# A change to a kernel

A Trainium2 kernel in raw Bass. Each change is traced through the code before it is run; then its result is given, and at the end why.

## The inputs

From the reference program:

~~~python
kernel_name = 'mk_prb_d1_jaxref_r8_dca872'
_drawn_inputs = setup_inputs
def setup_inputs(seed: int=0):
    np.random.seed(seed)
    _w = jnp.asarray
    def _L0_attn_setup():
        import jax, jax.numpy as jnp
        import numpy as np
        EMB = 128
        HEADS = 16
        HEAD_SIZE = EMB // HEADS
        B, T = (2, 256)
        key = jax.random.key(seed)
        k1, k2, k3 = jax.random.split(key, 3)
        x = jax.random.normal(k1, (B, T, EMB), dtype=jnp.float32)
        w_qkv = jax.random.normal(k2, (EMB, 3 * EMB), dtype=jnp.float32) * EMB ** (-0.5)
        w_proj = jax.random.normal(k3, (EMB, EMB), dtype=jnp.float32) * EMB ** (-0.5)
        b_proj = jnp.zeros((EMB,), dtype=jnp.float32)
        return {'x': x, 'w_qkv': w_qkv, 'w_proj': w_proj, 'b_proj': b_proj}
    _L0_attn_in = _L0_attn_setup()
    def _L0_ffn_setup():
        import jax, jax.numpy as jnp
        import numpy as np
        HIDDEN = 128
        INTER = 512
        N_EXPERTS = 8
        TOP_K = 2
        INIT_STD = 0.02
        key = jax.random.key(seed)
        ks = jax.random.split(key, 6)
        x = jax.random.normal(ks[0], (2, 128, HIDDEN), dtype=jnp.float32)
        Wg = jax.random.normal(ks[1], (N_EXPERTS, HIDDEN), dtype=jnp.float32) * INIT_STD
        W1 = jax.random.normal(ks[2], (N_EXPERTS, HIDDEN, INTER), dtype=jnp.float32) * INIT_STD
        b1 = jnp.zeros((N_EXPERTS, INTER), dtype=jnp.float32)
        W2 = jax.random.normal(ks[3], (N_EXPERTS, INTER, HIDDEN), dtype=jnp.float32) * INIT_STD
        b2 = jnp.zeros((N_EXPERTS, HIDDEN), dtype=jnp.float32)
        return {'x': x, 'Wg': Wg, 'W1': W1, 'b1': b1, 'W2': W2, 'b2': b2}
    _L0_ffn_in = _L0_ffn_setup()
    _d = {'L0_attn_x': _L0_attn_in['x'], 'L0_attn_w_qkv': _L0_attn_in['w_qkv'], 'L0_attn_w_proj': _L0_attn_in['w_proj'], 'L0_attn_b_proj': _L0_attn_in['b_proj'], 'L0_ffn_Wg': _L0_ffn_in['Wg'], 'L0_ffn_W1': _L0_ffn_in['W1'], 'L0_ffn_b1': _L0_ffn_in['b1'], 'L0_ffn_W2': _L0_ffn_in['W2'], 'L0_ffn_b2': _L0_ffn_in['b2']}
    _x0 = _d['L0_attn_x']
    _d['L0_attn_x'] = jax.random.normal(jax.random.fold_in(jax.random.key(seed), 1), (4, 1024, 128), dtype=_x0.dtype)
    del _x0
    return _d
def setup_inputs(seed=0):
    import zlib
    import numpy as np
    out = dict(_drawn_inputs(seed))
    spreads = {'L0_attn_b_proj': (0.0, 0.1), 'L0_ffn_b1': (0.0, 0.483), 'L0_ffn_b2': (0.0, 0.1)}
    factors = {}
    for name, (base, spread) in spreads.items():
        noise = np.random.default_rng([zlib.crc32(name.encode()), seed]).standard_normal(out[name].shape)
        drawn = base * np.exp(spread * noise) if base else spread * noise
        out[name] = jnp.asarray(drawn.astype(out[name].dtype))
    for name, factor in factors.items():
        out[name] = (out[name] * factor).astype(out[name].dtype)
    return out
~~~

## The kernel

This version passes the check below. Parts that the changes do not touch are left out, as marked.

~~~python
from contextlib import ExitStack
import concourse.bass as bass
import numpy as np
from concourse import mybir
F32 = mybir.dt.float32
F32R = mybir.dt.float32r
BF16 = mybir.dt.bfloat16
I32 = mybir.dt.int32
ACT = mybir.ActivationFunctionType
ALU = mybir.AluOpType
AX = mybir.AxisListType
B, T, C = 4, 1024, 128
TOK = B * T
P = 128
NT = TOK // P
TPB = T // P
H, D = 16, 8
HG = 4
G4 = H // HG
UNITS = B * G4
E, I = 8, 512
CH = I // P
W = 512
EPS = 1e-5
SCALE = float(D) ** -0.5
LOW = -3.0e38
MASKED = -1.0e30
BK = 256
TOPK = 2
NBLK = (TOPK * TOK - E) // BK + E
GB = 4
FILL = 384
SLOTS = NBLK * BK
XW = C + 1
SPARE = 6
BACK = TOPK * TOK + SPARE * P
THR = TOK // BK
VD = D + 1
VPAD = 32
K_ID, K_MASK, K_U, K_ONE = 0, P, P + W, 2 * P + W
K_RANK = 3 * P + W
K_THR = K_RANK + E
K_LOWER = K_THR + THR
K_BLK = K_LOWER + E * E
K_DEST = K_BLK + NBLK
CONSTS = K_DEST + TOPK * NT + SPARE
SUB = []
for c_, j_ in ((0, 0), (1, 0), (1, 4)):
    if c_ and not j_:
        SUB += [(1, [(j, W, W, 0)]) for j in range(4)]
    else:
        SUB += [(c_, [(j_, P * j_, W, 0)]), (c_, [(j_ + 1, P * j_ + P, 3 * P, 0), (j_ + 3, P * j_ + 3 * P, P, 3 * P)]),
                (c_, [(j_ + 2, P * j_ + 2 * P, 2 * P, 0)])]
NS = len(SUB)
COLS = [sum(x[2] for x in pieces) for c, pieces in SUB]
DIAG = [s for s, (c, pieces) in enumerate(SUB) if pieces[0][1] == P * pieces[0][0]]
SECOND = 3
MAXES = [[(0, 0, P, 0), (2, 0, 3 * P, 0)], [(3, 0, W, 0)], [(1, 0, 2 * P, 0), (5, W, 2 * P, 0)]] + \
        [[(i, 0, W, 1)] for i in range(4, TPB)] + [[(4, W, P, 0), (6, W, 3 * P, 0)], [(7, W, W, 0)]]
NM = HG * len(MAXES)
HALF_M = HG * 3
EARLY_M = 18
FFN_UNIT = list(range(3, UNITS - 1))
GROUP_OF = {u: f for f, u in enumerate(FFN_UNIT)}
NGRP = len(FFN_UNIT)
FIRST = [NBLK * f // NGRP for f in range(NGRP + 1)]
VG_TILES = [[TPB * b + t for t in x] for b in range(B) for x in ((0, 1, 2), (3, 4, 5), (6, 7))]
NORM_TILES = [range(0, 4), range(4, 8)] + [range(TPB * b, TPB * b + TPB) for b in range(1, B)]
PIECES = 13
CLEAR_FROM, CLEAR_UNTIL = (1, 0), (3, SECOND)
SCATTER_FROM, SCATTER_STEPS = 9, 20
VECTOR_NORMS = 3
BESIDE_M = 3
ROUTE = 12
def scatters_in(n, s):
    return CLEAR_FROM <= (n, s) < CLEAR_UNTIL
def blocks_of(f):
    return range(FIRST[f], FIRST[f + 1])
def uses(f, i):
    return sum(FIRST[g + 1] - FIRST[g] > i for g in range(f + 1))
def user_before(f, i):
    for g in range(f - 1, -1, -1):
        if FIRST[g + 1] - FIRST[g] > i:
            return g, FIRST[g] + i
    return None
def sent(lane, f):
    return len(range(lane, BK // P * FIRST[f], SPARE))
def half_of(f, i):
    return [b for b in blocks_of(f) if (b - FIRST[f]) // 2 == i]
def maxima():
    return [("max", n, m) for n in range(UNITS) for m in range(NM)]
def with_negations(group):
    return list(group) + [("negate", x[1], int(x[2] == NM - 1)) for x in group if x[2] in (HALF_M - 1, NM - 1)]
def setup_parts():
    parts = [("stats", 0), ("stats", 1), ("weights",), ("norm", 0), ("norm", 1), ("warm", -1, -3, 11)]
    parts += [("xt", 0), ("warm", -1, -2, 3), ("xt", 1)]
    parts += [("qk", 0, j, c) for c in range(2) for j in range(2)]
    parts += [("relay", 0)] + [("fetch", e) for e in range(E)] + [("relay", 1)]
    parts += [("vg", 0), ("stats", 2), ("vg", 1), ("vg", 2), ("stats", 3), ("norm", 2), ("norm", 3)]
    parts.append(("warm", -1, 0, 6))
    early = maxima()[:EARLY_M]
    for i, x in enumerate(early):
        parts.extend(AHEAD.get(i, []))
        parts.extend(with_negations([x]))
        if i + 1 == HALF_M + 1:
            parts.append(("rows", 0, 0))
    parts.extend(AHEAD[EARLY_M])
    return parts
AHEAD = {0: [("xt", 2)], 2: [("xt", 3)], 4: [("stats", 4), ("norm", 4), ("vg", 3)], 6: [("vg", 4)], 7: [("vg", 5)],
         8: [("xt", 4)], 10: [("xt", 5)], 12: [("vg", 6)], 13: [("vg", 7)], 14: [("vg", 8)], 16: [("xt", 6)],
         EARLY_M: [("xt", 7), ("vg", 9), ("vg", 10), ("vg", 11)]}
BESIDE = {
    (0, 0): [("relay", 2), ("w1", 0), ("clear", 0), ("clear", 1)],
    (0, 1): [("route", 0), ("route", 1), ("w1", 1), ("clear", 2), ("clear", 3)],
    (0, 2): [("route", 2), ("route", 3), ("w1", 2), ("w1_out", 0), ("clear", 4), ("clear", 5)],
    (0, 3): [("route", 4), ("gate",), ("prefix",), ("w1", 3), ("w1_out", 1), ("clear", 6), ("clear", 7)],
    (0, 4): [("route", 5), ("route", 6), ("w1_out", 2), ("clear", 8), ("clear", 9)],
    (0, 5): [("route", 7), ("route", 8), ("w1_out", 3), ("clear", 10), ("clear", 11)],
    (0, 6): [("route", 9), ("route", 10), ("w1", 4), ("clear", 12)],
    (0, 7): [("route", 11), ("w1", 5), ("w1_out", 4)],
    (0, 8): [("w1", 6), ("w1_out", 5)],
    (0, 9): [("w1", 7), ("w1_out", 6)],
    (1, 0): [("w1_out", 7), ("bias_out",)],
}
def row_phase(n, s, maxima):
    low, high = [x for x in maxima if x[2] % HG < 2], [x for x in maxima if x[2] % HG >= 2]
    first = [(low, 1), (high, 0)] if len(low) >= len(high) else [(high, 0), (low, 1)]
    parts = []
    for beside, half in first:
        parts += beside[:1] + [("scores", n, s, half)] + beside[1:]
    return parts
def counts(n):
    if n in GROUP_OF and GROUP_OF[n] > 0:
        rest = NM - BESIDE_M * len(blocks_of(GROUP_OF[n]))
        return [rest * (i + 1) // NS - rest * i // NS for i in range(NS)]
    first = [9, 9] if n == 0 else [5, 4]
    rest = 0 if n == UNITS - 1 else 27 - (BESIDE_M * len(blocks_of(0)) if n == FFN_UNIT[0] else 0)
    return first + [rest * (i + 1) // 8 - rest * i // 8 for i in range(8)]
def unit_parts(n, stream):
    parts, f, nf = [], GROUP_OF.get(n), GROUP_OF.get(n + 1)
    late_rows = []
    def take(count):
        group = with_negations([next(stream) for _ in range(count)])
        late_rows.extend(("rows",) + x[1:] for x in group if x[0] == "negate")
        return group
    def late_values():
        if n > 0:
            parts.extend([("values", n - 1, NS - 1), ("evacuate", n - 1, 1)])
    if n >= 1 and n + 2 < UNITS:
        parts.append(("relay", n + 2))
    if f:
        for b in blocks_of(f):
            parts.append(("hidden", f, b))
            if b - FIRST[f] == 1:
                late_values()
            parts.extend(take(BESIDE_M))
        if f + 1 < NGRP:
            parts.append(("load_up", f + 1))
    subs = [(b, u) for b in blocks_of(f) for u in range(BK // P)] if f is not None else []
    step_of = [6, 6, 7, 7, 8, 8] if f == 0 else list(range(2, 8)) if len(subs) == 6 else list(range(1, 9))
    for s in range(NS):
        due, late_rows[:] = list(late_rows), []
        group = take(counts(n)[s])
        parts.append(("step", n, s))
        only = [x for x in group if x[0] == "max"]
        parts.extend(row_phase(n, s, only[:4]))
        parts.extend(x for x in group if x not in only[:4])
        if s == 0 and not f:
            late_values()
        if nf and s in (8, 9):
            parts.append(("rows_in", nf, s - 8))
        if s > 0:
            parts.append(("values", n, s - 1))
        parts.extend(due)
        parts.extend(BESIDE.get((n, s), []))
        if s == 1 and n > 0:
            parts.append(("turn", n - 1, 1))
        parts.extend(("send", f) + x for x, at in zip(subs, step_of) if at == s - 1)
        parts.extend(("down", f) + x for x, at in zip(subs, step_of) if at == s)
        if s == SECOND:
            parts.append(("evacuate", n, 0))
        if s == 3 and n % G4 == 0 and n > 0:
            parts.append(("columns", n // G4 - 1, 1))
        if s == 5:
            parts.append(("turn", n, 0))
        if s in (4, 6) and (n == 6 or (n % G4 == 0 and n > G4)):
            parts.append(("project", 0 if n == 6 else n // G4 - 1, s // 2 - 2))
        if s in (2, 3, 4, 5) and n % G4 == 1 and n // G4 + 1 < B:
            parts.append(("qk", n // G4 + 1, s % 2, s // 2 - 1))
        if s == 7 and n % G4 == G4 - 1:
            parts.append(("columns", n // G4, 0))
        if s == NS - 1 and n == UNITS - 1:
            parts.append(("project", B - 1, 0))
        if (n, s) in ((2, 3), (2, 7)):
            parts.append(("load_up", 0) if s == 3 else ("load_down", 0))
        if f == 0 and s == 2:
            parts.append(("load_rows", 0))
        if f == 0 and s in (3, 5, 7, 8):
            parts.append(("reload", (3, 5, 7, 8).index(s)))
        if f == 0 and s in (4, 5):
            parts.append(("rows_in", 0, s - 4))
        if f == 0 and s == 5:
            for b in blocks_of(0):
                parts.append(("hidden", 0, b))
                parts.extend(take(BESIDE_M))
            parts.append(("load_up", 1))
        if s == (9 if f == 0 else 8) and f is not None and f + 1 < NGRP:
            parts.append(("load_down", f + 1))
        if nf and s == 6:
            parts.append(("load_rows", nf))
        step = NS * n + s - SCATTER_FROM
        if 0 <= step < SCATTER_STEPS:
            parts.extend([("scatter", 0, 0)] * (TOPK * NT * (step + 1) // SCATTER_STEPS - TOPK * NT * step // SCATTER_STEPS))
        if n == UNITS - 1 and s in (0, 2):
            parts.extend(("fetch_back", b) for b in range(B) if (b > 0) == (s > 0))
        if n == UNITS - 1 and s in (2, 4, 6, 8):
            b = (2, 4, 6, 8).index(s)
            parts.append(("combine", b))
            if b < B - 1:
                parts.append(("store", b, 0))
    parts.extend(late_rows)
    return parts
def aim(n, s):
    if (n, s) == (0, 0):
        return 0
    return 2900 if n in GROUP_OF else 3300 if n == UNITS - 1 else 4000
def array_use(part):
    what = part[0]
    if what == "scores":
        return COLS[part[2]] // 2
    if what == "values":
        return 4 * COLS[part[2]]
    if what == "max":
        return W // 4
    return {"turn": 1024, "xt": 1024, "columns": 1024, "rows_in": 1024, "project": 2048, "down": 2048, "rows": 256,
            "qk": 3 * W, "vg": 9 * (C + E), "hidden": 12 * BK}.get(what, 0)
def fill(parts):
    out = []
    for i, x in enumerate(parts):
        if x[0] != "step":
            out.append(x)
            continue
        end = next((j for j in range(i + 1, len(parts)) if parts[j][0] == "step" or parts[j][0] == "hidden"), len(parts))
        n, s = x[1:]
        short = aim(n, s) - sum(array_use(y) for y in parts[i:end])
        if short > 0:
            out.append(("warm", n, s, -(-short // FILL)))
    return out
def schedule():
    parts, stream = setup_parts(), iter(maxima()[EARLY_M:])
    for n in range(UNITS):
        parts += unit_parts(n, stream)
    n = UNITS - 1
    parts += [("store", B - 1, 0), ("values", n, NS - 1), ("warm", n, NS, 4), ("evacuate", n, 1), ("turn", n, 1),
              ("warm", n, NS + 1, 4), ("columns", B - 1, 1), ("warm", n, NS + 2, 3), ("project", B - 1, 1),
              ("store", B - 1, 1)]
    parts = fill(parts)
    scatters = iter([(t, k) for k in range(TOPK) for t in range(NT)])
    return [("scatter",) + next(scatters) if x[0] == "scatter" else x for x in parts]
SCHED = schedule()
FREES = {"xt": "D", "qk": "D", "vg": "A", "max": "D", "prefix": "D", "rows": "A", "turn": "D", "columns": "A",
         "project": "D", "rows_in": "D", "down": "D"}
AUX = [x for x in SCHED if x[0] in FREES]
AUXI = {x: i for i, x in enumerate(AUX)}
NEXT_AUX = {x: next((y for y in SCHED[i:] if y[0] in FREES), None) for i, x in enumerate(SCHED) if x[0] == "warm"}
D_AFTER = {x: sum(FREES[y[0]] == "D" for y in AUX[:i + 1]) for i, x in enumerate(AUX)}
A_AFTER = {x: sum(FREES[y[0]] == "A" for y in AUX[:i + 1]) for i, x in enumerate(AUX)}
PAIRS = [x for x in SCHED if x[0] in ("scores", "hidden")]
PAIRI = {x: i for i, x in enumerate(PAIRS)}
HIGH = {x: i for i, x in enumerate(x for x in SCHED if x[0] in ("xt", "qk", "rows_in"))}
NORMS = {x: i for i, x in enumerate(x for x in SCHED if x[0] == "norm")}
STATS = {x: i for i, x in enumerate(x for x in SCHED if x[0] == "stats")}
XT = {x: i for i, x in enumerate(x for x in SCHED if x[0] == "xt")}
VALS = {x: i for i, x in enumerate(x for x in SCHED if x[0] == "values")}
EVAC = {x: i for i, x in enumerate(x for x in SCHED if x[0] == "evacuate")}
SELS = {x: i for i, x in enumerate(x for x in SCHED if x[0] == "scores" and x[2] in DIAG and not scatters_in(*x[1:3]))}
CLEARS = {x: i for i, x in enumerate(x for x in SCHED if x[0] == "scores" and x[2] in DIAG and scatters_in(*x[1:3]))}
TURNS = {x: i for i, x in enumerate(x for x in SCHED if x[0] == "turn")}
PROJ = {x: i for i, x in enumerate(x for x in SCHED if x[0] == "project")}
ROWS = {x: i for i, x in enumerate(x for x in SCHED if x[0] == "rows")}
RELAYS = [x for x in SCHED if x[0] == "relay"]
LAST_MAX = {(n, c): max(D_AFTER["max", n, m] for m in (range(HALF_M) if c == 0 else range(HALF_M, NM)))
            for n in range(UNITS) for c in range(2)}
PACED = {x: [y for y in SCHED[:i] if y[0] == "scores"][-1] for i, x in enumerate(SCHED)
         if x[0] == "scatter" and any(y[0] == "scores" for y in SCHED[:i])}
def both(table, n, s):
    return max(table["scores", n, s, half] for half in range(2)) + 1
def norm_of(r):
    return next(i for i, tiles in enumerate(NORM_TILES) if 4 * r in tiles)
def relays(n):
    return 16 * (6 + 7 * (n // 3))
def wait(eng, sem, value):
    if value > 0:
        eng.wait_ge(sem, value)
def bcast(ap, n):
    return ap.unsqueeze(len(ap.shape)).to_broadcast([*ap.shape, n])
def mid(ap, n):
    return ap.unsqueeze(1).to_broadcast([ap.shape[0], n, ap.shape[1]])
def layer_kernel(nc, x, w_qkv, w_proj, b_proj, Wg, W1, b1, W2, b2, consts, out):
    ctx = ExitStack()
    with ctx:
        def sb(name, shape, dt=F32):
            return ctx.enter_context(nc.sbuf_tensor(name, shape, dt))
        def sem(name):
            return ctx.enter_context(nc.semaphore(name))
# ... lines 306 to 310 left out
        blk_no = cst[0:1, K_BLK:K_BLK + NBLK]
        dest = [cst[:, K_DEST + NT * k:K_DEST + NT * k + NT] for k in range(TOPK)]
        spare = cst[:, K_DEST + TOPK * NT:K_DEST + TOPK * NT + SPARE]
        wall = sb("wall", [P, 3 * C + E])
        wh, wl = sb("wh", [P, 3 * C + E], F32R), sb("wl", [P, 3 * C + E], F32R)
        wp = sb("wp", [P, C])
        smallT, b2sum = sb("smallT", [P, 72]), sb("b2sum", [P, C])
        b1T, wgT = smallT[:, 0:32], smallT[:, 64:72]
        xrow = sb("xrow", [P, NT, XW])
        xn = xrow[:, :, 0:C]
        xh, xl = sb("xh", [P, TOK], F32R), sb("xl", [P, TOK], F32R)
# ... lines 322 to 325 left out
        zero = cmask[:, 0:C]
        v = sb("v", [P, NT * H * VD + VPAD])
        probs = sb("probs", [P, 2, HG, W])
        maxes, mrow = sb("maxes", [P, TPB, 2, HG]), sb("mrow", [P, 4, HG])
# ... lines 330 to 341 left out
        eb = sb("eb", [1, NBLK], I32)
        r12, posi = (wall[:, TOPK * NT * i:TOPK * NT * (i + 1)].rearrange("p (k t) -> p k t", k=TOPK) for i in range(2))
        posi = posi.bitcast(I32)
        w1_in = hid[:, :, :, :].rearrange("p a b c -> p (a b c)").rearrange("p (e i) -> p e i", i=I)
# ... lines 346 to 352 left out
        def gtile(i):
            return tmp[:, i * NT * E:(i + 1) * NT * E].rearrange("p (t e) -> p t e", e=E)
        norms = tmp[:, 6 * NT * E:]
        stats, meanvar = (norms[:, a * NT:(a + k) * NT].rearrange("p (t s) -> p t s", s=k) for a, k in ((0, 6), (6, 2)))
        rstd, veps = norms[:, 8 * NT:9 * NT], norms[:, 9 * NT:10 * NT]
        logits, eq, first1, rest, first2, slotv = (gtile(i) for i in range(6))
        scan = [attnT[:, 416 * i:416 * i + 416].rearrange("p (t e) -> p t e", e=E) for i in range(2)]
# ... lines 360 to 367 left out
        sc = [ctx.enter_context(nc.psum_tensor(f"sc{i}", [P, 2, W], F32)) for i in range(2)]
        aux = [ctx.enter_context(nc.psum_tensor(f"aux{i}", [P, W], F32)) for i in range(3)]
        ov = ctx.enter_context(nc.psum_tensor("ov", [P, W], F32))
        w1_scr = nc.dram_tensor("w1_scr", [E, P, 2 * I], F32, kind="Internal").ap()
        b1_scr = nc.dram_tensor("b1_scr", [P, E, CH], F32, kind="Internal").ap()
        b2_scr = nc.dram_tensor("b2_scr", [E, C], F32, kind="Internal").ap()
        xs = nc.dram_tensor("xs", [SLOTS, XW], F32, kind="Internal").ap()
        ys = nc.dram_tensor("ys", [BACK, C], F32, kind="Internal").ap()
        x_v = x.rearrange("b (t p) c -> p b t c", p=P)
        out_v = out.rearrange("b (t p) c -> p b t c", p=P)
        x_loaded = [sem(f"x_loaded{i}") for i in range(len(NORM_TILES))]
        c_loaded, s_loaded, w_loaded = sem("c_loaded"), sem("s_loaded"), sem("w_loaded")
        w1_loaded, p_loaded, b_stored, xs_zero = sem("w1_loaded"), sem("p_loaded"), sem("b_stored"), sem("xs_zero")
        b_loaded, b_summed = sem("b_loaded"), sem("b_summed")
        chain, small_zero, smallT_ready, smallT_done = sem("chain"), sem("small_zero"), sem("smallT_ready"), sem("smallT_done")
        pchain, mv_ready, rstd_ready = sem("pchain"), sem("mv_ready"), sem("rstd_ready")
        xn_ready = [sem(f"xn_ready{i}") for i in range(len(NORM_TILES))]
        wall_ready, wh_done, wl_done = sem("wall_ready"), sem("wh_done"), sem("wl_done")
        w1h_done, w1l_done, w1_stored = sem("w1h_done"), sem("w1l_done"), sem("w1_stored")
        zeroed, zrow_zero, v_ones = sem("zeroed"), sem("zrow_zero"), sem("v_ones")
        cnt_ready, dlt_ready, ex_ready, slots_ready = sem("cnt_ready"), sem("dlt_ready"), sem("ex_ready"), sem("slots_ready")
        scattered, reloaded, gathered = sem("scattered"), [sem(f"reloaded{b}") for b in range(B)], [sem(f"gathered{b}") for b in range(B)]
        relayed = [sem(f"relayed{i}") for i in range(3)]
        aux_ready, aux_d, aux_a, high_done = sem("aux_ready"), sem("aux_d"), sem("aux_a"), sem("high_done")
# ... lines 392 to 400 left out
        def bank(part):
            return aux[AUXI[part] % 3]
        def pair(part):
            return sc[PAIRI[part] % 2]
        @block.sync
        def _(sp):
            for i, tiles in enumerate(NORM_TILES):
                t0, m = tiles[0], len(tiles)
                sp.dma_start(xn[:, t0:t0 + m, :], x_v[:, t0 // TPB, t0 % TPB:t0 % TPB + m]).then_inc(x_loaded[i], 16)
                if i == 1:
# ... lines 411 to 417 left out
            for part in SCHED:
                what = part[0]
                if what == "relay":
                    n = part[1]
                    i, rows = n % 3, slice(32 * (n % G4), 32 * (n % G4) + 32)
                    if n < 3:
                        sp.wait_ge(zeroed, 7)
                    else:
                        sp.wait_ge(sc_ready, both(PAIRI, n - 3, NS - 1))
                    if n % G4 == 0:
# ... lines 428 to 460 left out
                elif what == "reload":
                    b = part[1]
                    if b == 0:
                        sp.wait_ge(scattered, 16 * TOPK * NT)
                    sp.dma_start(res[:, TPB * b:TPB * b + TPB, :], x_v[:, b]).then_inc(reloaded[b], 16)
                elif what == "load_rows":
                    f = part[1]
                    if f == 0:
                        sp.wait_ge(scattered, 16 * TOPK * NT)
                    else:
                        sp.wait_ge(aux_ready, AUXI["rows_in", f - 1, 1] + 1)
                        sp.wait_ge(back_ready, f)
                    sp.dma_start(xsin[:, 0:2 * len(blocks_of(f)), :],
                                 xs[BK * FIRST[f]:BK * FIRST[f + 1]].rearrange("(t p) c -> p t c", p=P)) \
                        .then_inc(rows_loaded, 16)
# ... lines 476 to 505 left out
                    sp.wait_ge(aux_ready, AUXI["qk", B - 1, 1, 1] + 1)
                    rows = ys[TOPK * T * b:TOPK * T * (b + 1)].rearrange("(t p k) c -> k p t c", p=P, k=TOPK)
                    for k in range(TOPK):
                        sp.dma_start(yg[k][:, TPB * b:TPB * b + TPB, :], rows[k]).then_inc(gathered[b], 16)
                elif what == "store":
                    b, c = part[1:]
                    tiles = range(TPB) if b < B - 1 else range(4 * c, 4 * c + 4)
                    if b < B - 1:
                        sp.wait_ge(comb2_done, b + 1)
                    else:
                        sp.wait_ge(aux_d, D_AFTER["project", b, c])
                    t0, m = tiles[0], len(tiles)
                    sp.dma_start(out_v[:, b, t0:t0 + m], res[:, TPB * b + t0:TPB * b + t0 + m, :]).then_inc(stored, 16)
            sp.wait_ge(stored, 16 * (B + 1))
        @block.gpsimd
        def _(pool):
            nc.gpsimd.memset(small, 0.0).then_inc(small_zero, 1)
            nc.gpsimd.memset(half_[:, :], -0.5).then_inc(pchain, 1)
            for i in range(3):
                nc.gpsimd.memset(kT[i][:, :].bitcast(F32), 1.0).then_inc(zeroed, 1)
            for i in range(3):
                nc.gpsimd.memset(qT[i][:, :].bitcast(F32), 0.0).then_inc(zeroed, 1)
            nc.gpsimd.memset(mneg[:, :, :, :], 0.0).then_inc(zeroed, 1)
            chains = 1
            for part in SCHED:
                what = part[0]
                if what == "stats":
                    i = part[1]
                    t = slice(NORM_TILES[i][0], NORM_TILES[i][-1] + 1)
                    pool.wait_ge(mv_ready, i + 1)
                    nc.gpsimd.tensor_scalar(veps[:, t], meanvar[:, t, 1], EPS, None, ALU.add).then_inc(pchain, 1)
                    chains += 1
                    pool.wait_ge(pchain, chains)
                    nc.gpsimd.tensor_tensor(rstd[:, t], veps[:, t], half_[:, 0:len(NORM_TILES[i])], ALU.pow) \
                        .then_inc(rstd_ready, 1)
                elif what == "norm" and part[1] >= VECTOR_NORMS:
                    i = part[1]
                    pool.wait_ge(rstd_ready, i + 1)
                    for t in NORM_TILES[i]:
                        last_ = nc.gpsimd.tensor_scalar(xn[:, t, :], xn[:, t, :], meanvar[:, t, 0:1], rstd[:, t:t + 1],
                                                        ALU.subtract, ALU.mult)
                        if t % 4 == 3:
                            last_.then_inc(xn_ready[i], 1)
                elif what == "weights":
                    pool.wait_ge(wh_done, 1)
                    nc.gpsimd.tensor_tensor(wl[:, :], wall[:, :], wh[:, :].bitcast(F32), ALU.subtract).then_inc(wl_done, 1)
                    pool.wait_ge(b_loaded, 32)
                    nc.gpsimd.tensor_tensor(b2s, b2s, bps, ALU.add).then_inc(b_summed, 1)
                    nc.gpsimd.memset(zrow[:, :, 0:C], 0.0).then_inc(zrow_zero, 1)
                    pool.wait_ge(c_loaded, 16)
                    nc.gpsimd.tensor_copy(zrow[:, :, C], spare).then_inc(dest_set, 1)
                    nc.gpsimd.tensor_copy(xrow[:, :, C], dest[0]).then_inc(dest_set, 1)
                elif what == "w1":
                    e = part[1]
                    pool.wait_ge(w1h_done, e + 1)
                    nc.gpsimd.tensor_tensor(w1b[e % GB][:, 1, :], w1_in[:, e, :], w1b[e % GB][:, 0, :].bitcast(F32),
                                            ALU.subtract).then_inc(w1l_done, 1)
                elif what == "scatter":
                    t, k = part[1:]
                    if part in PACED:
                        pool.wait_ge(sc_done, PAIRI[PACED[part]] + 1)
                    if (t, k) == (0, 0):
                        pool.wait_ge(slots_ready, 1)
                        for i, tiles in enumerate(NORM_TILES):
                            pool.wait_ge(xn_ready[i], len(tiles) // 4)
                        pool.wait_ge(xs_zero, 16 * PIECES)
                    if (t, k) == (0, 1):
                        pool.wait_ge(scattered, 16 * NT)
                        nc.gpsimd.tensor_copy(xrow[:, :, C], dest[1]).then_inc(dest_set, 1)
                        pool.wait_ge(dest_set, 3)
                    nc.gpsimd.indirect_dma_start(
                        out=xs[:, :], out_offset=bass.IndirectOffsetOnAxis(ap=posi[:, k, t:t + 1], axis=0),
                        in_=xrow[:, t, :], in_offset=None).then_inc(scattered, 16)
                elif part in SELS:
                    s, half = part[2:]
                    pool.wait_ge(sc_done, PAIRI[part] + 1)
                    for _, _, _, at in SUB[s][1]:
                        block_ = probs[:, s % 2, 2 * half:2 * half + 2, at:at + P]
                        last_ = nc.gpsimd.affine_select(out=block_, in_=block_, compare_op=ALU.is_ge, fill=0.0, base=0,
                                                        pattern=[[0, 2], [1, P]], channel_multiplier=-1)
                    last_.then_inc(sel_done, 1)
                elif what == "rows_in" and part[2] == 1:
                    f = part[1]
                    subs = BK // P * len(blocks_of(f))
                    pool.wait_ge(rows_loaded, 16 * (f + 1))
                    nc.gpsimd.tensor_copy(back[:, f % 2, 0:subs], xsin[:, 0:subs, C]).then_inc(back_ready, 1)
                elif what == "send":
                    f, b, u = part[1:]
                    i = BK // P * (b - FIRST[f]) + u
                    pool.wait_ge(back_ready, f + 1)
                    pool.wait_ge(aux_d, D_AFTER["down", f, b, u])
                    lane, turn_ = (BK // P * b + u) % SPARE, (BK // P * b + u) // SPARE
                    wait(pool, returned[lane], 16 * turn_)
                    nc.gpsimd.indirect_dma_start(
                        out=ys[:, :], out_offset=bass.IndirectOffsetOnAxis(ap=back[:, f % 2, i:i + 1], axis=0),
                        in_=ysb[:, i, :], in_offset=None).then_inc(returned[lane], 16)
        @block.scalar
        def _(act):
            act.dma_start(cst[:, :], consts).then_inc(c_loaded, 16)
            act.wait_ge(small_zero, 1)
            act.dma_start(small[0:32, :], b1.rearrange("e (c p) -> (e c) p", p=P)).then_inc(s_loaded, 16)
            act.dma_start(small[64:72, :], Wg).then_inc(s_loaded, 16)
            act.wait_ge(zeroed, 1)
            one = kT[0][:, 0:1].bitcast(F32)
            nc.scalar.copy(v[:, :], one.to_broadcast([P, NT * H * VD + VPAD])).then_inc(v_ones, 1)
            for part in SCHED:
                what = part[0]
                if part == ("relay", 0):
                    act.wait_ge(zeroed, 7)
                    act.wait_ge(aux_d, D_AFTER["qk", 0, 1, 1])
                    for r in range(3):
                        act.dma_start(qT[0][r:P:4, :].bitcast(F32), (kqh, kqh, kql)[r][0:32, 1, :].bitcast(F32)) \
                            .then_inc(relayed[0], 16)
                elif what == "weights":
                    act.wait_ge(wall_ready, 1)
                    nc.scalar.copy(wh[:, :], wall[:, :]).then_inc(wh_done, 1)
                elif what == "xt":
                    r = part[1]
                    act.wait_ge(aux_ready, AUXI[part] + 1)
                    nc.scalar.copy(xh[:, W * r:W * r + W], bank(part)[:, :]).then_inc(high_done, 1)
                elif what == "qk":
                    b, j, c = part[1:]
                    act.wait_ge(aux_ready, AUXI[part] + 1)
                    if b > 0:
                        act.wait_ge(relayed[(G4 * b - 1) % 3], relays(G4 * b - 1))
                    nc.scalar.copy(kqh[:, j, W * c:W * c + W], bank(part)[:, :]).then_inc(high_done, 1)
                elif what == "vg":
                    tiles = VG_TILES[part[1]]
                    t0, m = tiles[0], len(tiles)
                    act.wait_ge(aux_ready, AUXI[part] + 1)
                    if t0 == 0:
                        act.wait_ge(v_ones, 1)
                    src = bank(part)[:, 0:(C + E) * m].rearrange("p (t n) -> p t n", t=m)
                    dst = v[:, H * VD * t0:H * VD * (t0 + m)].rearrange("p (t h d) -> p t h d", h=H, d=VD)
                    nc.scalar.copy(dst[:, :, :, 0:D], src[:, :, 0:C].rearrange("p t (h d) -> p t h d", d=D))
                    nc.scalar.copy(logits[:, t0:t0 + m, :], src[:, :, C:C + E]).then_inc(aux_a, 1)
                elif what == "w1":
                    e = part[1]
                    if e == 0:
                        act.wait_ge(w1_loaded, 16 * E)
                    if e >= GB:
# ... lines 647 to 651 left out
                elif what == "rows":
                    act.wait_ge(aux_ready, AUXI[part] + 1)
                    i = ROWS[part]
                    for c in range(2):
                        before = sum(1 for x, k in ROWS.items() if k < i and x[2] == c)
                        wait(act, rows_set[c], 16 * before)
                    nc.scalar.copy(mT[:, :].bitcast(F32R), bank(part)[:, 0:P]).then_inc(aux_a, 1)
# ... lines 659 to 668 left out
                elif what == "hidden":
# ... lines 670 to 673 left out
                    if user_before(f, i):
                        act.wait_ge(aux_ready, AUXI[("down",) + user_before(f, i) + (1,)] + 1)
                    else:
                        act.wait_ge(w1l_done, E)
                    for ch in range(CH):
# ... lines 679 to 682 left out
                elif what == "evacuate":
                    n, c = part[1:]
                    act.wait_ge(pv_done, VALS["values", n, SECOND - 1 if c == 0 else NS - 1] + 1)
                    if (n, c) == (0, 0):
                        act.wait_ge(b_summed, 1)
                    if ("turn", n - 1, c) in TURNS:
                        act.wait_ge(aux_ready, AUXI["turn", n - 1, c] + 1)
                    nc.scalar.copy(ot[:, c, :], ov[:, :]).then_inc(ot_evac, 1)
                elif what == "rows_in":
                    f, i = part[1:]
                    cols = BK * len(half_of(f, i))
                    act.wait_ge(aux_ready, AUXI[part] + 1)
                    if f > 0:
# ... lines 696 to 702 left out
        def _(pe):
            def aux_free(part):
                i = AUXI[part] - 3
                if i >= 0:
                    if FREES[AUX[i][0]] == "D":
                        pe.wait_ge(aux_d, D_AFTER[AUX[i]])
                    else:
                        pe.wait_ge(aux_a, A_AFTER[AUX[i]])
            def split_product(out_, wh_, wl_, mh, ml):
                nc.tensor.matmul(out_, wh_, mh, start=True, stop=False)
                nc.tensor.matmul(out_, wh_, ml, start=False, stop=False)
                return nc.tensor.matmul(out_, wl_, mh, start=False, stop=True)
            def split_tokens(dst, tok):
                nc.tensor.matmul(dst, xh[:, tok], wh[:, 2 * C:3 * C + E], start=True, stop=False)
                nc.tensor.matmul(dst, xh[:, tok], wl[:, 2 * C:3 * C + E], start=False, stop=False)
                return nc.tensor.matmul(dst, xl[:, tok], wh[:, 2 * C:3 * C + E], start=False, stop=True)
# ... lines 719 to 721 left out
            for part in SCHED:
# ... lines 723 to 777 left out
                elif what == "values":
                    n, s = part[1:]
                    c, pieces = SUB[s]
                    if pieces[0][0] == 0 and ("evacuate", n - 1 + c, 1 - c) in EVAC:
                        pe.wait_ge(ot_evac, EVAC["evacuate", n - 1 + c, 1 - c] + 1)
                    if s in DIAG and scatters_in(n, s):
                        pe.wait_ge(cleared, both(CLEARS, n, s))
                    elif s in DIAG:
                        pe.wait_ge(sel_done, both(SELS, n, s))
                    else:
                        pe.wait_ge(sc_done, both(PAIRI, n, s))
                    for j, q, cols, at in pieces:
# ... lines 790 to 795 left out
                elif what == "warm":
                    unit = NEXT_AUX[part]
                    if unit:
                        aux_free(unit)
                        src = kT[0] if part[2] < 0 else wh
                        if part[2] == -3:
                            pe.wait_ge(zeroed, 1)
# ... lines 803 to 817 left out
                elif what == "project":
# ... lines 819 to 826 left out
                    last_.then_inc(aux_ready, 1)
                elif what == "rows_in":
                    f, i = part[1:]
                    pe.wait_ge(rows_loaded, 16 * (f + 1))
                    for t in range(BK // P * len(half_of(f, i))):
                        last_ = nc.tensor.transpose(bank(part)[:, P * t:P * t + P], xsin[:, GB * i + t, 0:C], ident)
                    last_.then_inc(aux_ready, 1)
                elif what == "hidden":
# ... lines 835 to 837 left out
                    pe.wait_ge(up_loaded[i], 16 * uses(f, i))
                    pe.wait_ge(aux_d, D_AFTER["rows_in", f, i // 2])
                    cols = slice(BK * i, BK * i + BK)
                    for ch in range(CH):
# ... lines 842 to 855 left out
        def _(dve):
            links = [0]
            def link(ins):
                links[0] += 1
                ins.then_inc(chain, 1)
                dve.wait_ge(chain, links[0])
            def best(top, rank, values_):
                link(nc.vector.reduce_max(top, values_, axis=AX.X))
                link(nc.vector.tensor_tensor(eq, values_, bcast(top, E), ALU.is_equal))
                link(nc.vector.tensor_tensor(eq, eq, mid(rank8, NT), ALU.mult))
                link(nc.vector.reduce_max(rank, eq, axis=AX.X))
            def route(step):
                pre, tot = cnts[:, 0:E], cnts[:, E:2 * E]
                if step == 0:
                    dve.wait_ge(aux_a, A_AFTER["vg", len(VG_TILES) - 1])
                    nc.vector.memset(scan[0], 0.0)
                    link(nc.vector.memset(scan[1], 0.0))
# ... lines 873 to 880 left out
                elif step == 4:
                    link(nc.vector.tensor_tensor(first2, eq, bcast(c2, E), ALU.is_equal))
                    nc.vector.tensor_tensor(dlt, top2, top1, ALU.subtract).then_inc(dlt_ready, 1)
                    sel = scan[0][:, 17:17 + NT, :]
                    link(nc.vector.tensor_tensor(sel, first1, first2, ALU.add))
                    nc.vector.reduce_sum(cnt8, sel.rearrange("p t e -> p e t"), axis=AX.X).then_inc(cnt_ready, 1)
# ... lines 887 to 896 left out
                elif step in (6, 7, 8):
                    for i in ((0, 1), (2, 3), (4,))[step - 6]:
                        src, dst, d = scan[i % 2], scan[1 - i % 2], 2 ** i
                        link(nc.vector.tensor_tensor(dst[:, 16:16 + NT, :], src[:, 16:16 + NT, :],
                                                     src[:, 16 - d:16 - d + NT, :], ALU.add))
                    if step == 8:
                        link(nc.vector.tensor_tensor(slotv, scan[1][:, 16:16 + NT, :], mid(basep, NT), ALU.add))
                elif step in (9, 10):
                    link(nc.vector.tensor_tensor(eq, (first1, first2)[step - 9], slotv, ALU.mult))
                    link(nc.vector.reduce_sum(pos, eq, axis=AX.X))
                    link(nc.vector.tensor_copy(posi[:, step - 9, :], pos))
                else:
                    link(nc.vector.tensor_tensor(ebc, bcast(blk_no, E), mid(cuminc[0:1, :], NBLK), ALU.is_ge))
                    link(nc.vector.reduce_sum(ebf, ebc, axis=AX.X))
# ... lines 911 to 916 left out
            def low_part(part, dst, high, cols):
                dve.wait_ge(high_done, HIGH[part] + 1)
                nc.vector.tensor_tensor(dst, bank(part)[:, 0:cols], high.bitcast(F32), ALU.subtract).then_inc(aux_d, 1)
            def negated_maxima(n, c):
                i = 2 * n + c
                dve.wait_ge(aux_d, LAST_MAX[n, c])
                wait(dve, aux_ready, AUXI["rows", n, 0] + 1 if c else (AUXI["rows", n - 1, 1] + 1 if n else 0))
                nc.vector.reduce_max(mrow[:, :, :], maxes[:, 4 * c:4 * c + 4].rearrange("p t s h -> p t h s"),
                                     axis=AX.X).then_inc(mrow_done, 1)
# ... lines 926 to 933 left out
            for part in SCHED:
# ... lines 935 to 944 left out
                elif what == "weights":
# ... lines 946 to 951 left out
                    nc.vector.tensor_copy(wall[:, 3 * C:3 * C + E], wgT).then_inc(wall_ready, 1)
                elif what == "norm" and part[1] < VECTOR_NORMS:
                    i = part[1]
                    dve.wait_ge(mv_ready, i + 1)
# ... lines 956 to 968 left out
                elif what == "max":
# ... lines 970 to 973 left out
                    for i, _, cols, slot in MAXES[s]:
                        dst, src = maxes[:, i, slot, h:h + 1], bank(part)[:, at:at + cols]
                        if slot:
                            last_ = nc.vector.reduce_max(dst, src, axis=AX.X)
                        else:
                            last_ = nc.vector.tensor_tensor_reduce(out=junk[:, AUXI[part] % 3, at:at + cols], in0=src,
                                                                   in1=cmask[:, W - cols:W], scale=1.0, scalar=LOW,
# ... lines 981 to 1006 left out
                elif what == "project":
# ... lines 1008 to 1013 left out
                    nc.vector.tensor_tensor(dst, bank(part)[:, :].rearrange("p (t c) -> p t c", c=C), dst,
                                            ALU.add).then_inc(aux_d, 1)
                elif what == "rows_in":
                    f, i = part[1:]
                    cols = BK * len(half_of(f, i))
                    low_part(part, xsl[:, W * i:W * i + cols], xsh[:, W * i:W * i + cols], cols)
                elif what == "down":
                    f, b, u = part[1:]
                    i = b - FIRST[f]
                    dve.wait_ge(aux_ready, AUXI[part] + 1)
                    if i == 0 and u == 0:
                        for lane in range(SPARE):
                            wait(dve, returned[lane], 16 * sent(lane, f))
                    nc.vector.tensor_tensor(ysb[:, BK // P * i + u, :], bank(part)[:, 0:C], bias[i][:, CH:CH + C],
                                            ALU.add).then_inc(aux_d, 1)
                elif what == "combine":
                    b = part[1]
                    dve.wait_ge(gathered[b], 16 * TOPK)
                    if b < B - 1:
                        dve.wait_ge(aux_d, D_AFTER["project", b, 1])
                    else:
                        dve.wait_ge(reloaded[b], 16)
                    for k in range(TOPK):
# ... lines 1037 to 1043 left out
_INS = ["L0_attn_x", "L0_attn_w_qkv", "L0_attn_w_proj", "L0_attn_b_proj", "L0_ffn_Wg", "L0_ffn_W1", "L0_ffn_b1",
        "L0_ffn_W2", "L0_ffn_b2"]
def shape_constants():
# ... lines 1047 to 1055 left out
    for k in range(TOPK):
        c[:, K_DEST + NT * k:K_DEST + NT * k + NT] = TOPK * (P * np.arange(NT)[None, :] + np.arange(P)[:, None]) + k
    c[:, K_DEST + TOPK * NT:] = TOPK * TOK + P * np.arange(SPARE)[None, :] + np.arange(P)[:, None]
    return c
def kernel(**inputs):
# ... lines 1061 to 1064 left out
    for name in _INS:
        a = np.ascontiguousarray(inputs[name])
        arrays[f"in_{name}"] = a
        args.append(nc.dram_tensor(f"in_{name}", a.shape, mybir.dt.from_np(a.dtype), kind="ExternalInput").ap())
    arrays["shape_consts"] = shape_constants()
    args.append(nc.dram_tensor("shape_consts", (P, CONSTS), F32, kind="ExternalInput").ap())
    args.append(nc.dram_tensor("out_0", (B, T, C), F32, kind="ExternalOutput").ap())
# ... lines 1072 to 1075 left out
~~~

## The check

Each version is built for the chip and then run in the instruction-level simulator with its race detector on. The run must end, and the outputs must be finite and agree with the reference within bounds. A version can fail by a data race, a semaphore race, a deadlock, NaN or inf, wrong values, a read of memory that it has not written, or a refusal by the build. The simulator fills memory that was never written with NaN and refuses most reads of bytes that still belong to an earlier tile.

## Change 1, to the kernel above

~~~diff
--- before.py
+++ after.py
@@ -69,6 +69,7 @@
 PIECES = 13
 CLEAR_FROM, CLEAR_UNTIL = (1, 0), (3, SECOND)
 SCATTER_FROM, SCATTER_STEPS = 9, 20
+BURST = 5
 VECTOR_NORMS = 3
 BESIDE_M = 3
 ROUTE = 12
@@ -157,7 +158,7 @@
         if f + 1 < NGRP:
             parts.append(("load_up", f + 1))
     subs = [(b, u) for b in blocks_of(f) for u in range(BK // P)] if f is not None else []
-    step_of = [6, 6, 7, 7, 8, 8] if f == 0 else list(range(2, 8)) if len(subs) == 6 else list(range(1, 9))
+    step_of = [7, 7, 8, 8, 9, 9] if f == 0 else list(range(2, 8)) if len(subs) == 6 else list(range(1, 9))
     for s in range(NS):
         due, late_rows[:] = list(late_rows), []
         group = take(counts(n)[s])
@@ -193,13 +194,13 @@
             parts.append(("project", B - 1, 0))
         if (n, s) in ((2, 3), (2, 7)):
             parts.append(("load_up", 0) if s == 3 else ("load_down", 0))
-        if f == 0 and s == 2:
+        if f == 0 and s == 3:
             parts.append(("load_rows", 0))
         if f == 0 and s in (3, 5, 7, 8):
             parts.append(("reload", (3, 5, 7, 8).index(s)))
-        if f == 0 and s in (4, 5):
-            parts.append(("rows_in", 0, s - 4))
-        if f == 0 and s == 5:
+        if f == 0 and s in (5, 6):
+            parts.append(("rows_in", 0, s - 5))
+        if f == 0 and s == 6:
             for b in blocks_of(0):
                 parts.append(("hidden", 0, b))
                 parts.extend(take(BESIDE_M))
@@ -573,6 +574,8 @@
                         pool.wait_ge(scattered, 16 * NT)
                         nc.gpsimd.tensor_copy(xrow[:, :, C], dest[1]).then_inc(dest_set, 1)
                         pool.wait_ge(dest_set, 3)
+                    if (NT * k + t) % BURST == 0 and NT * k + t > 0:
+                        pool.wait_ge(scattered, 16 * (NT * k + t))
                     nc.gpsimd.indirect_dma_start(
                         out=xs[:, :], out_offset=bass.IndirectOffsetOnAxis(ap=posi[:, k, t:t + 1], axis=0),
                         in_=xrow[:, t, :], in_offset=None).then_inc(scattered, 16)
~~~

### Trace

1. The diff, hunk by hunk.
 - `BURST = 5`: a new constant, with no memory of its own.
 - `step_of` for `f == 0` goes from `[6, 6, 7, 7, 8, 8]` to `[7, 7, 8, 8, 9, 9]`. It places the `down` and `send` parts of group 0 (aux banks, `ysb`, `ys`, `returned`).
 - `load_rows 0` moves from s 2 to s 3 (`xsin`, `rows_loaded`, `scattered`).
 - `rows_in 0` moves from s 4, 5 to s 5, 6 (aux banks, `xsh`, `xsl`, `back`).
 - The `hidden 0` block, with its `take` calls and `load_up 1`, moves from s 5 to s 6 (`sc` pairs).
 - In the pool's `scatter` branch a wait on `scattered` is added before every fifth scatter.

2. Sizes needed later. `SUB` has 3 + 4 + 3 = 10 entries, so `NS` = 10 and s runs 0 to 9. `NBLK` = (8192 - 8) // 256 + 8 = 39. `FFN_UNIT` is 3 to 14, so `NGRP` = 12 and `FIRST` begins 0, 3, 6, 9, 13. Group 0 runs in unit 3 with blocks 0, 1, 2 and six subs: (0,0), (0,1), (1,0), (1,1), (2,0), (2,1).

3. The burst wait. Can `pool.wait_ge(scattered, 16 * (NT * k + t))` ask for more than was issued, or be met by the wrong increments? At index 0 it is skipped. At index 5 five scatters have been issued and the wait is for 80. At index 35 it is 560 after 35 scatters, and at index 60 it is 960 after 60. The target always equals 16 times everything issued, so only full completion of all of them meets it. The Trainium skill's DMA page warns of a wait that a later DMA's early increments can fill; here no later scatter has been issued when the wait runs. The existing wait at index 32 for 512 is of the same kind. The waits need only DMAs already issued on the pool queue, so no cycle arises from them.

4. `load_rows 0` at s 3. Scatter parts cover `0 <= NS * n + s - 9 < 20`, which is (0,9) through (2,8), all before unit 3. SP waits `scattered, 16 * TOPK * NT` = 1024 for `load_rows`, then again for `reload 0`, appended just after it at s 3. Neither wait depends on later SP work, so the move is sound.

5. `rows_in 0` and `hidden 0`. Do they keep their order? At s 6 `rows_in 0 1` is appended, then the three `hidden` parts, then `load_up 1`, and then `load_rows 1` under `nf and s == 6`. `load_rows 1` waits for `AUXI["rows_in", 0, 1] + 1` and `back_ready` 1, both from parts earlier in the schedule. `rows_in 1` follows at s 8 and 9, after `hidden 0`. The lines guarding reuse of `xsh` under `if f > 0` are left out. `AUXI`, `PAIRI` and the `D_AFTER` counts are recomputed from the new order.

6. The stream of maxima. `counts(3)` gives 5, 4 and then 27 - 9 = 18 spread over eight steps, 27 in all; the hidden block takes 9 more, 36 = `NM`. Moving the block shifts which step a maximum sits in, not the total. The `rows` parts of negations produced inside the block go to `late_rows` and come out as `due` at s 7. Nothing is lost there.

7. The new `step_of`. The placing lines are `parts.extend(("send", f) + x for x, at in zip(subs, step_of) if at == s - 1)` and the same for `down` with `at == s`. By hand for group 0:
 - (0,0), (0,1) with at 7: down at s 7, send at s 8.
 - (1,0), (1,1) with at 8: down at s 8, send at s 9.
 - (2,0), (2,1) with at 9: down at s 9, send needs s = 10.

 The loop is `for s in range(NS)`, so s = 10 never comes. Does anything else append these sends? After the loop only `late_rows` is added; the tail of `schedule()` adds stores, values, warm, evacuate, turn, columns and project. Group 1's `subs` hold only blocks 3 to 5. The old maximum was 8, with send at s 9; the other groups end at 7 or 8. So `send 0 2 0` and `send 0 2 1` vanish from `SCHED`.

8. Who needs them? The pool's send branch ends with `.then_inc(returned[lane], 16)`, the only printed increment of `returned`. The lane is `(BK // P * b + u) % SPARE`: with b = 2 the indices are 4 and 5, so lanes 4 and 5, turn 0. Lanes 0 to 3 do reach 16 through the four sends that remain. No table is keyed on `send`, so construction raises no missing key.

9. The waiting side is in DVE's `down`: at `i == 0 and u == 0`, for every lane, `wait(dve, returned[lane], 16 * sent(lane, f))`. For f = 0, `range(lane, 0, 6)` is empty, so nothing is waited for. For f = 1 in unit 4, at `down 1 3 0`, `sent(4, 1)` = len(range(4, 6, 6)) = 1, so DVE waits for `returned[4]` >= 16. Lane 5 is the same.

10. Can a later send raise lane 4? The next index on lane 4 is 10, that is b = 5, u = 0, in group 1. That send first has `pool.wait_ge(aux_d, D_AFTER["down", f, b, u])`, which needs the `down` of block 5 on DVE, behind the stuck `down 1 3 0`. It also has `wait(pool, returned[lane], 16 * turn_)` with turn 1, needing the very 16 that is missing. The cycle closes on every schedule: DVE stops in unit 4, `aux_d` stops, and pool, PE and SP follow.

11. Weak places beside it. The unsent rows of `ys` would stay unwritten for `fetch_back`, but that belongs to unit 15, well after the stall. `load_down 1` at s 9 stands after `down 0 2 1`; its waits are left out. Neither comes before the stall.

12. Weighing. The burst wait and the moved loads close cleanly. The two lost sends are certain from the printed lines, and their first effect is DVE waiting for ever on `returned[4]` at `down 1 3 0`. The forecast is a deadlock, ranked above the unwritten-read in `ys`, which execution should not reach.

Verdict before the run: it deadlocks (chance of passing: 2 in 100).

### Result

The version deadlocked.

~~~text
DeadlockException: Deadlock detected!
simulate(): machine quiescent with 6 timeline(s) still parked — deadlock:
  Core 0: PL waits for DVE, DVE waits for PL.
  Core 0: PL is stuck at I-2044 (EventSemaphore, just before kernel.py:602): aux_d (Sem152) is 223 and must be >= 224. DVE I-10946 (TensorTensor, kernel.py:1030) would add 1, but comes 1 instruction after I-10945, where DVE is stuck; 519 more instructions would add to it.
  Core 0: DVE is stuck at I-10945 (EventSemaphore, just before kernel.py:1030): returned4 (Sem182) is 0 and must be >= 16. PL I-2075 (DMACopy, kernel.py:602) would add 16, but comes 16 instructions after I-2044, where PL is stuck; 11 more instructions would add to it.
  Core 0: ACT is stuck at I-3297 (TensorCopy, kernel.py:704): aux_ready (Sem151) is 249 and must be >= 251. PE I-6115 (Matmult, kernel.py:855) would add 1, but comes 4 instructions after I-6111, where PE is stuck; 545 more instructions would add to it.
  Core 0: SP is stuck at I-441 (DMACopy, kernel.py:455): aux_a (Sem153) is 23 and must be >= 25. ACT I-3297 (TensorCopy, kernel.py:704) would add 1, but ACT is stuck at it; 28 more instructions would add to it.
  Core 0: PE is stuck at I-6111 (EventSemaphore, just before kernel.py:855): aux_d (Sem152) is 223 and must be >= 224. DVE I-10946 (TensorTensor, kernel.py:1030) would add 1, but comes 1 instruction after I-10945, where DVE is stuck; 519 more instructions would add to it.
~~~

## Trying a fix

Steps 7 to 10 found this. `returned4` is 0 at DVE I-10945 because `send 0 2 0` is never scheduled; PL I-2075, its next increment, stands behind I-2044, which needs `aux_d` 224 from DVE I-10946. One repair is to emit the sends due after step 9.

~~~diff
--- before.py
+++ after.py
@@ -220,4 +220,5 @@
             if b < B - 1:
                 parts.append(("store", b, 0))
+    parts.extend(("send", f) + x for x, at in zip(subs, step_of) if at == NS - 1)
     parts.extend(late_rows)
     return parts
~~~

The two lost sends now close unit 3, after their `down` parts and before `down 1 3 0`, so lanes 4 and 5 reach 16. Only group 0 has a step of 9, so no send is doubled. Both wait only on earlier parts, and the failed run already passed the burst waits and the moved loads. The remaining risk is a fault after unit 4 that the stall hid; it looks small, since later groups keep their steps. Chance of passing: 92 in 100.

The patched version passed the check.

The patched version passed, so all six sends of group 0 fit the waits of the later groups in that run; it was not run on a chip. The patch cures the fault: it emits the sends due past the loop and adds no wait beyond those that the `send` branch already has. It keeps the whole change. The two `parts.extend` lines that place `down` and `send` would be another place, with each send put in its `down` step; that was not run.

## Why change 1 failed

Where one producer's increment is left out of the schedule, a count that includes it arrives only if another increment, one not held behind the wait itself, makes it up, and here none does; the waits were right and the schedule was short. The rule comes from the code: `if at == s - 1` needs one step after the last `down`, and `NS` bounds the loop. Before the change the last `down` stood one step inside that bound. A chip would hang too: the Trainium skill's page on debugging hangs names an unsatisfiable semaphore wait as a cause.

The trace in hindsight. The forecast was right. Step 7 decided it, by running the `at == s - 1` condition to s = 10, and steps 9 and 10 closed the cycle.

Step 10 says that the later send first has the wait on `aux_d`, but `pool.wait_ge(back_ready, f + 1)` stands before it; that count comes from `rows_in 1 1` in unit 3 and was met before the pool stopped. Step 11 ends with a false sentence: it says that neither weak place comes before the stall, but `load_down 1` stands at s 9 of unit 3, while `down 1 3 0`, where DVE stops, is at s 2 of unit 4. Only the `ys` read comes after the stall. The forecast rests on neither.

Step 5 left the `xsh` guard under `if f > 0` open, and step 11 the waits of `load_down`; both lines are left out. The patched version keeps the burst wait, the moved loads and the new `step_of`, so the check accepts them together. The unwritten `ys` rows of step 11 were not reached in the failing run; the patched version sends them.

To carry over. When a change moves entries of a schedule that emits a follow-up one step later, check that the last entry plus one still lies inside the loop or that its follow-up is emitted after the loop, and find which waits count the follow-ups that would be dropped.
